# Conditioned top-6 mixture-of-experts feed-forward with a shared expert

A Trainium2 kernel in raw Bass, and a series of changes to it. Each change is traced through the code, then its result is given.

The first phase walks 16 chunks of 512 tokens: the tensor engine mixes `x`, applies `W2`, computes gate logits and the shared expert, while the scalar and vector engines split operands into high and low `F32R` parts, activate, route and merge the first 64 tokens of each expert. Rows with their scores go to the DRAM `table`, and the shared result plus residual goes to `out`. The second phase walks 32 expert pairs: gpsimd gathers 128 rows into `hg[q]`, the tensor engine runs both experts, the vector engine scales by score, and gpsimd scatter-adds into `out`. SBUF is laid out by hand with overlays, the eight PSUM banks are assigned by hand, and many buffers have two slots. Every engine has its own stream and its own `Fori` loops, and only explicit semaphore counts, most of them linear in the chunk or pair index, order them.

## The inputs

The reference program's inputs, by name, type and shape:

~~~text
x: float32 [128, 64, 512]
cond_1024: float32 [128, 256]
L0_cond_W3: float32 [256, 512]
L0_cond_b3: float32 [512]
L0_cond_W2: float32 [512, 512]
L0_cond_b2: float32 [512]
L0_ffn_gate_w: float32 [64, 512]
L0_ffn_w_gate: float32 [64, 512, 352]
L0_ffn_w_up: float32 [64, 512, 352]
L0_ffn_w_down: float32 [64, 352, 512]
L0_ffn_sw_gate: float32 [512, 704]
L0_ffn_sw_up: float32 [512, 704]
L0_ffn_sw_down: float32 [704, 512]
~~~

## The kernel

This version passes the check below.

~~~python
import concourse.bass as bass
from concourse import mybir
from contextlib import ExitStack
from types import SimpleNamespace
F32 = mybir.dt.float32
F32R = mybir.dt.float32r
I32 = mybir.dt.int32
ALU = mybir.AluOpType
ACT = mybir.ActivationFunctionType
AX = mybir.AxisListType.X
P = 128
TOPK = 6
CAP = 64
EXP_UNDERFLOW = -87.3365447
TAKEN = 5.0
SENTINEL = 1.0
def adaln_moe_ffn_kernel(nc, x, cond, W3, b3, W2, b2, gate_w, w_gate, w_up, w_down,
                         sw_gate, sw_up, sw_down, out):
    B, N, D = x.shape
    T = B * N
    Q = cond.shape[1]
    E, _, I = w_gate.shape
    IS = sw_gate.shape[1]
    CH = 512
    NCH = T // CH
    J = CH // P
    KC = D // P
    QC = Q // P
    BPT = P // N
    BPC = CH // N
    NT = IS // P
    TAIL = IS - NT * P
    KT = NT + 1
    GT = 2 * NT + 1
    ROW = D + E
    IT = -(-I // P)
    ITAIL = I - (IT - 1) * P
    NP = E // 2
    NR = CAP // 8
    assert P == 2 * CAP and N == CAP and TAIL == P // 2 and B == P and NP * 2 == E and E == 64
    xf = x.rearrange("b n d -> (b n) d")
    of = out
    table = nc.dram_tensor("table", [T + CAP, ROW], F32, kind="Internal").ap()
    ctx = ExitStack()
    with ctx:
        arena_bytes = 207 * 1024 + 512
        arena = ctx.enter_context(nc.sbuf_tensor("arena", [P, arena_bytes // 4], F32))
        base = nc.sbuf_base - arena_bytes
        class Place:
            def __init__(self, at):
                self.at = at
            def __call__(self, name, shape, dt=F32):
                n = 4
                for s in shape[1:]:
                    n *= s
                t = nc.alloc_sbuf_tensor_at(name, shape, dt, offset=self.at)
                self.at += -(-n // 32) * 32
                assert self.at <= base + arena_bytes, (name, self.at - base)
                return t
        def sem(name):
            return ctx.enter_context(nc.semaphore(name))
        fore = Place(base)
        w2h = fore("w2h", [P, KC, D], F32R)
        w2l = fore("w2l", [P, KC, D], F32R)
        guh = fore("guh", [P, KC, 2 * IS], F32R)
        gul = fore("gul", [P, KC, 2 * IS], F32R)
        xh = fore("xh", [P, 2, D], F32R)
        xl = fore("xl", [P, 2, D], F32R)
        xm = fore("xm", [P, 2, CH])
        xmh = fore("xmh", [P, KC, CH], F32R)
        xml = fore("xml", [P, KC, CH], F32R)
        aft = Place(base)
        wg = [aft(f"wg{s}", [P, 2, KC * I]) for s in range(2)]
        wu = [aft(f"wu{s}", [P, 2, KC * I]) for s in range(2)]
        wd = [aft(f"wd{s}", [P, 2, IT, D]) for s in range(2)]
        hg = [aft(f"hg{s}", [P, ROW]) for s in range(2)]
        hgt = [aft(f"hgt{s}", [P, KC, P]) for s in range(2)]
        esilu = [aft(f"esilu{s}", [P, IT, CAP]) for s in range(2)]
        eact = [aft(f"eact{s}", [P, IT, CAP]) for s in range(2)]
        ysc = [aft(f"ysc{s}", [P, D]) for s in range(2)]
        assert aft.at <= fore.at, (aft.at - base, fore.at - base)
        keep = Place(fore.at)
        sdh = keep("sdh", [P, KT, D], F32R)
        sdl = keep("sdl", [P, KT, D], F32R)
        gwh = keep("gwh", [P, KC, E], F32R)
        gwl = keep("gwl", [P, KC, E], F32R)
        hh = keep("hh", [P, KC, CH], F32R)
        hl = keep("hl", [P, KC, CH], F32R)
        h32 = keep("h32", [P, 2, CH])
        prod = keep("prod", [P, 2, CH])
        outst = keep("outst", [P, 2, D])
        hrow = keep("hrow", [P, J, ROW])
        qT = keep("qT", [P, KC, B])
        ident = keep("ident", [P, P])
        mixr = keep("mixr", [P, P], F32R)
        b2c = keep("b2c", [P, KC])
        b3c = keep("b3c", [P, KC])
        tokrank = keep("tokrank", [P, T // P])
        top = keep("top", [P, J, 8])
        pick = keep("pick", [P, J, 8])
        z = keep("z", [P, J, E])
        zx = keep("zx", [P, J, E + 2])
        marked = keep("marked", [P, J, E + 2])
        ez_at = keep.at
        ez = keep("ez", [P, J, E])
        ranks = keep("ranks", [P, J, E])
        ssum = keep("ssum", [P, J])
        rsum = keep("rsum", [P, J])
        cand = keep("cand", [E, CAP + CH])
        first = keep("first", [E, CAP])
        slot_no = keep("slot_no", [NP, P])
        firstp = keep("firstp", [NP, P])
        slotp = keep("slotp", [NP, P])
        idx_pair = keep("idx_pair", [P, NP], I32)
        idx_hi = keep("idx_hi", [CAP, NP], I32)
        gidx = [keep(f"gidx{s}", [P, 1], I32) for s in range(2)]
        sidx = [keep(f"sidx{s}", [CAP, 1], I32) for s in range(2)]
        x_at = keep.at
        x32 = keep("x32", [P, 2 * J * D])
        a_at = keep.at
        ah = keep("ah", [P, KT, CH], F32R)
        al = keep("al", [P, KT, CH], F32R)
        st = Place(a_at)
        stage = [st(f"stage{s}", [P, 4 * D]) for s in range(3)]
        assert st.at <= keep.at
        cs = Place(x_at + J * D * 4)
        w3s = cs("w3s", [P, QC, D])
        conds = cs("conds", [B, Q])
        condT = cs("condT", [P, QC, B])
        assert cs.at <= a_at
        gws = cs("gws", [E, D])
        assert cs.at <= a_at
        mix32 = Place(ez_at)("mix32", [P, P])
        zrows = hrow[0:CAP, 0, :]
        bank = [ctx.enter_context(nc.psum_tensor(f"bank{i}", [P, 512], F32)) for i in range(8)]
        names = """cond_loaded bias_loaded x_loaded zero_rows pads_stored gate_loaded
            consts_ident consts_mix mix32_ready mixr_ready condT_filled condT_ready q_filled q_ready
            gateT_filled gwh_ready gwl_ready stage_split_h stage_split_l slotno_ready presets
            xh_ready xl_ready xt_filled xm_ready xmh_ready xml_ready
            cond_filled cond_taken hh_ready hl_ready rows_filled rows_taken
            logits_filled route_step z_ready exp_ready ranks_ready scores_ready table_stored
            ranksT_filled merge_step
            gu_filled silu_ready prod_ready ah_ready al_ready down_filled down_taken
            rank_step slots_filled slots_ready idx_copied
            rowsT_filled rowsT_ready egate_filled esilu_ready eact_ready edown_filled y_ready
            scattered passed""".split()
        stage_loaded = [sem(f"stage_loaded{s}") for s in range(3)]
        out_stored = [sem(f"out_stored{s}") for s in range(2)]
        gathered = [sem(f"gathered{s}") for s in range(2)]
        wgu_loaded = [sem(f"wgu_loaded{s}") for s in range(2)]
        wd_loaded = [sem(f"wd_loaded{s}") for s in range(2)]
        s = SimpleNamespace(**{n: sem(n) for n in names})
        def wait(eng, semaphore, value):
            if isinstance(value, int) and value <= 0:
                return
            eng.wait_ge(semaphore, value)
        def of_slot(each, p, q):
            return each // 2 * p + each - each // 2 * q
        def wait_apart(eng, semaphore, value):
            if isinstance(value, int):
                wait(eng, semaphore, value)
            else:
                eng.wait_ge(semaphore, value)
                eng.sem_inc(s.passed, 1)
        w2v = W2.rearrange("(kc p) o -> p kc o", p=P)
        sgv = sw_gate.rearrange("(kc p) i -> p kc i", p=P)
        suv = sw_up.rearrange("(kc p) i -> p kc i", p=P)
        sdv = sw_down[0:NT * P, :].rearrange("(k p) o -> p k o", p=P)
        def stage_view(n, k, w):
            return stage[n % 3][:, 0:k * w].rearrange("p (k w) -> p k w", k=k)
        pieces = [([(w2v, stage_view(0, KC, D))], [(w2h[:, :, :], w2l[:, :, :], stage_view(0, KC, D))])]
        for src, at in ((sgv, 0), (suv, 1)):
            for k0 in (0, 2):
                v = stage_view(len(pieces), 2, IS)
                main = slice(at * NT * P, (at + 1) * NT * P)
                tail = slice(2 * NT * P + at * TAIL, 2 * NT * P + (at + 1) * TAIL)
                pieces.append(([(src[:, k0:k0 + 2, :], v)],
                               [(guh[:, k0:k0 + 2, main], gul[:, k0:k0 + 2, main], v[:, :, 0:NT * P]),
                                (guh[:, k0:k0 + 2, tail], gul[:, k0:k0 + 2, tail], v[:, :, NT * P:IS])]))
        v = stage_view(len(pieces), 3, D)
        pieces.append(([(sdv[:, 0:3, :], v)], [(sdh[:, 0:3, :], sdl[:, 0:3, :], v)]))
        v = stage_view(len(pieces), 3, D)
        pieces.append(([(sdv[:, 3:NT, :], v[:, 0:NT - 3, :]), (sw_down[NT * P:IS, :], v[0:TAIL, NT - 3, :])],
                       [(sdh[:, 3:NT, :], sdl[:, 3:NT, :], v[:, 0:NT - 3, :]),
                        (sdh[0:TAIL, NT, :], sdl[0:TAIL, NT, :], v[0:TAIL, NT - 3, :])]))
        splits_before = [sum(len(p[1]) for p in pieces[:n]) for n in range(len(pieces) + 1)]
        loads_before = [sum(len(p[0]) for q, p in enumerate(pieces[:n]) if q % 3 == (n - 1) % 3)
                        for n in range(1, len(pieces) + 1)]
        W2_SPLIT, GU_SPLIT, SD_SPLIT = splits_before[1], splits_before[5], splits_before[7]
        def x_tile(n, j):
            return x32[:, bass.ds((n % 2) * (J * D) + j * D, D)]
        def x_chunk(n):
            return x32[:, bass.ds((n % 2) * (J * D), J * D)]
        def xm_tile(t, j):
            return t[:, :, j * P:(j + 1) * P]
        block = ctx.enter_context(nc.Block())
        @block.sync
        def _(sp):
            def load_x(n):
                wait(sp, s.down_taken, J * (n - 1))
                sp.dma_start(x_chunk(n).rearrange("p (j d) -> p j d", j=J),
                             xf[bass.ds(n * CH, CH), :].rearrange("(j p) d -> p j d", p=P)).then_inc(s.x_loaded, 16)
            def store_rows(n):
                sp.wait_ge(s.q_ready, 1)
                sp.wait_ge(s.scores_ready, n + 1)
                sp.wait_ge(s.rows_taken, KC * (n + 1))
                sp.dma_start(table[bass.ds(n * CH, CH), :].rearrange("(j p) r -> p j r", p=P),
                             hrow[:, :, :]).then_inc(s.table_stored, 16)
            def store_out(c, j):
                sp.wait_ge(s.down_taken, J * c + j + 1)
                sp.dma_start(of[bass.ds(c * CH + j * P, P), :], outst[:, j % 2, :]).then_inc(out_stored[j % 2], 16)
            def chunk(c, last):
                if not last:
                    load_x(c + 1)
                store_rows(c)
                for j in range(J):
                    store_out(c, j)
            sp.dma_start(conds[:, :], cond).then_inc(s.cond_loaded, 16)
            sp.dma_start(w3s[:, :, :], W3.rearrange("(k p) o -> p k o", p=P)).then_inc(s.cond_loaded, 16)
            sp.dma_start(x32[:, 0:J * D].rearrange("p (j d) -> p j d", j=J),
                         xf[0:CH, :].rearrange("(j p) d -> p j d", p=P)).then_inc(s.x_loaded, 16)
            with nc.allow_non_contiguous_dma(reason="two vectors of 512 elements, once"):
                sp.dma_start(b3c[:, :], b3.rearrange("(k p) -> p k", p=P)).then_inc(s.bias_loaded, 16)
                sp.dma_start(b2c[:, :], b2.rearrange("(k p) -> p k", p=P)).then_inc(s.bias_loaded, 16)
            sp.dma_start(gws[:, :], gate_w).then_inc(s.gate_loaded, 16)
            sp.wait_ge(s.zero_rows, 1)
            sp.dma_start(table[T:T + CAP, :], zrows).then_inc(s.pads_stored, 16)
            sp.dma_start(of[T:T + CAP, :], zrows[:, 0:D]).then_inc(s.pads_stored, 16)
            for n, (loads, _) in enumerate(pieces):
                if n >= 3:
                    sp.wait_ge(s.stage_split_l, splits_before[n - 2])
                for src, dst in loads:
                    sp.dma_start(dst, src).then_inc(stage_loaded[n % 3], 16)
            sp.wait_ge(s.q_ready, 1)
            sp.wait_ge(s.gateT_filled, 1)
            sp.wait_ge(s.mixr_ready, 1)
            with sp.Fori(0, NCH - 1) as c:
                chunk(c, False)
            chunk(NCH - 1, True)
            def pairs(w, how, **kw):
                return w.rearrange(how, two=2, **kw)
            gv = pairs(w_gate, "(two e) (p kc) n -> e p two (kc n)", kc=KC)
            uv = pairs(w_up, "(two e) (p kc) n -> e p two (kc n)", kc=KC)
            dv = w_down.rearrange("(two e) i d -> e i two d", two=2)
            def load_pair(p, q, first_pair):
                wait(sp, s.egate_filled, 2 * (p - 1) if not first_pair else 0)
                sp.dma_start(wg[q][:, :, :], gv[bass.ds(p, 1)].rearrange("o p two n -> (o p) two n")).then_inc(wgu_loaded[q], 16)
                sp.dma_start(wu[q][:, :, :], uv[bass.ds(p, 1)].rearrange("o p two n -> (o p) two n")).then_inc(wgu_loaded[q], 16)
                wait(sp, s.edown_filled, 2 * (p - 1) if not first_pair else 0)
                for it in range(IT):
                    m = ITAIL if it == IT - 1 else P
                    sp.dma_start(wd[q][0:m, :, it, :],
                                 dv[bass.ds(p, 1), it * P:it * P + m].rearrange("o p two n -> (o p) two n")).then_inc(wd_loaded[q], 16)
            sp.wait_ge(s.gu_filled, GT * NCH)
            load_pair(0, 0, True)
            load_pair(1, 1, True)
            with sp.Fori(1, NP // 2) as i:
                for q in range(2):
                    load_pair(2 * i + q, q, False)
            for q in range(2):
                sp.wait_ge(out_stored[q], 32 * NCH)
            sp.wait_ge(s.table_stored, 16 * NCH)
            sp.wait_ge(s.pads_stored, 32)
            sp.wait_ge(s.scattered, 32 * NP)
        @block.gpsimd
        def _(pool):
            nc.gpsimd.memset(ident[:, :], 0.0).then_inc(s.consts_ident, 1)
            pool.wait_ge(s.consts_ident, 1)
            nc.gpsimd.affine_select(out=ident[:, :], in_=ident[:, :], compare_op=ALU.not_equal, fill=1.0, base=0,
                                    pattern=[[-1, P]], channel_multiplier=1).then_inc(s.consts_ident, 1)
            nc.gpsimd.iota(tokrank[:, :], pattern=[[-P, T // P]], base=T, channel_multiplier=-1,
                           allow_small_or_imprecise_dtypes=True).then_inc(s.slotno_ready, 1)
            nc.gpsimd.iota(slot_no[:, :], pattern=[[0, 2], [1, CAP]], base=0, channel_multiplier=0,
                           allow_small_or_imprecise_dtypes=True).then_inc(s.slotno_ready, 1)
            def gather(p, q):
                nc.gpsimd.tensor_copy(gidx[q][:, :], idx_pair[:, bass.ds(p, 1)])
                nc.gpsimd.tensor_copy(sidx[q][:, :], idx_hi[:, bass.ds(p, 1)]).then_inc(s.idx_copied, 1)
                wait(pool, s.y_ready, p - 1)
                wait_apart(pool, s.idx_copied, p + 1)
                nc.gpsimd.indirect_dma_start(
                    out=hg[q][:, :], out_offset=None, in_=table,
                    in_offset=bass.IndirectOffsetOnAxis(ap=gidx[q][:, :], axis=0)).then_inc(gathered[q], 16)
            def scatter(p, q):
                for e, idx in ((0, gidx[q][0:CAP, :]), (1, sidx[q][:, :])):
                    if e == 0:
                        pool.wait_ge(s.y_ready, p + 1)
                    wait_apart(pool, s.scattered, 32 * p + 16 * e)
                    nc.gpsimd.indirect_dma_start(
                        out=of, out_offset=bass.IndirectOffsetOnAxis(ap=idx, axis=0),
                        in_=ysc[q][e * CAP:(e + 1) * CAP, :], in_offset=None,
                        compute_op=ALU.add).then_inc(s.scattered, 16)
            pool.wait_ge(s.slots_ready, 1)
            pool.wait_ge(s.table_stored, 16 * NCH)
            pool.wait_ge(s.pads_stored, 32)
            pool.wait_ge(s.down_taken, J * NCH)
            for q in range(2):
                pool.wait_ge(out_stored[q], 32 * NCH)
            gather(0, 0)
            gather(1, 1)
            scatter(0, 0)
            with pool.Fori(0, NP // 2 - 1) as i:
                for q in range(2):
                    p = 2 * i + 1 + q
                    pool.wait_ge(s.scattered, 32 * p)
                    gather(p + 1, q)
                    scatter(p, 1 - q)
            scatter(NP - 1, 1)
            pool.wait_ge(s.scattered, 32 * NP)
        @block.scalar
        def _(act):
            def copy(o, i):
                return nc.scalar.activation(o, i, ACT.Copy)
            def split_x(n, j):
                if j == 0:
                    act.wait_ge(s.x_loaded, 16 * (n + 1))
                wait(act, s.xt_filled, J * n + j - 1)
                copy(xh[:, j % 2, :], x_tile(n, j)).then_inc(s.xh_ready, 1)
            def split_xm(n, j):
                if j == 0:
                    wait(act, s.cond_filled, KC * n)
                act.wait_ge(s.xm_ready, J * n + j + 1)
                copy(xm_tile(xmh, j), xm[:, j % 2, :].rearrange("p (k t) -> p k t", k=KC)).then_inc(s.xmh_ready, 1)
            def take_cond(n, oc):
                act.wait_ge(s.cond_filled, KC * n + oc + 1)
                if oc >= 2:
                    act.wait_ge(s.rows_filled, KC * n + oc - 1)
                    act.wait_ge(s.hl_ready, KC * n + oc - 1)
                else:
                    wait(act, s.rows_filled, KC * n)
                    wait(act, s.hl_ready, KC * n)
                if oc == 0:
                    wait(act, s.gu_filled, GT * n)
                nc.scalar.activation(h32[:, oc % 2, :], bank[5 + oc % 2][:, :], ACT.Relu,
                                     bias=b2c[:, oc:oc + 1]).then_inc(s.cond_taken, 1)
                act.wait_ge(s.cond_taken, KC * n + oc + 1)
                copy(hh[:, oc, :], h32[:, oc % 2, :]).then_inc(s.hh_ready, 1)
            def take_rows(n, oc):
                if oc == 0:
                    wait(act, s.table_stored, 16 * n)
                act.wait_ge(s.rows_filled, KC * n + oc + 1)
                copy(hrow[:, :, oc * P:(oc + 1) * P],
                     bank[2 * (oc % 2)][:, :].rearrange("p (j f) -> p j f", j=J)).then_inc(s.rows_taken, 1)
            def exp_scores(c):
                act.wait_ge(s.z_ready, c + 1)
                nc.scalar.activation(ez[:, :, :], z[:, :, :], ACT.Exp).then_inc(s.exp_ready, 1)
            def silu(c, i):
                t = min(2 * i, GT - 1)
                act.wait_ge(s.gu_filled, GT * c + t + 1)
                wait(act, s.al_ready, KT * c + max(i - 1, 0))
                m = TAIL if i == NT else P
                nc.scalar.activation(prod[0:m, i % 2, :], bank[t % 3][0:m, :], ACT.Silu).then_inc(s.silu_ready, 1)
            def split_a(c, i):
                if i == 0:
                    wait(act, s.down_filled, J * c)
                act.wait_ge(s.prod_ready, KT * c + i + 1)
                m = TAIL if i == NT else P
                copy(ah[0:m, i, :], prod[0:m, i % 2, :]).then_inc(s.ah_ready, 1)
            def chunk(c, last):
                n = c + 1
                silu(c, 0)
                if not last:
                    split_x(n, 0)
                    split_x(n, 1)
                exp_scores(c)
                silu(c, 1)
                split_a(c, 0)
                silu(c, 2)
                split_a(c, 1)
                if not last:
                    split_x(n, 2)
                    split_x(n, 3)
                    split_xm(n, 0)
                    split_xm(n, 1)
                silu(c, 3)
                split_a(c, 2)
                if not last:
                    split_xm(n, 2)
                    split_xm(n, 3)
                silu(c, 4)
                split_a(c, 3)
                silu(c, 5)
                split_a(c, 4)
                split_a(c, 5)
                if not last:
                    adaln(n)
            def adaln(n):
                take_cond(n, 0)
                take_cond(n, 1)
                take_rows(n, 0)
                take_cond(n, 2)
                take_rows(n, 1)
                take_cond(n, 3)
                take_rows(n, 2)
                take_rows(n, 3)
            act.wait_ge(s.mix32_ready, 1)
            copy(mixr[:, :], mix32[:, :]).then_inc(s.mixr_ready, 1)
            split_x(0, 0)
            split_x(0, 1)
            act.wait_ge(s.condT_filled, 1)
            copy(condT[:, :, :], bank[5][:, 0:QC * B].rearrange("p (k b) -> p k b", k=QC)).then_inc(s.condT_ready, 1)
            act.wait_ge(s.bias_loaded, 32)
            act.wait_ge(s.q_filled, 1)
            for fc in range(KC):
                last = nc.scalar.activation(qT[:, fc, :], bank[6][:, fc * B:(fc + 1) * B], ACT.Relu,
                                            bias=b3c[:, fc:fc + 1])
            last.then_inc(s.q_ready, 1)
            def split_piece(n):
                act.wait_ge(stage_loaded[n % 3], 16 * loads_before[n])
                for h_part, _, src in pieces[n][1]:
                    copy(h_part, src).then_inc(s.stage_split_h, 1)
            split_piece(0)
            for j in range(J):
                if j + 2 < J:
                    split_x(0, j + 2)
                split_xm(0, j)
            act.wait_ge(s.gateT_filled, 1)
            copy(gwh[:, :, :], bank[7][:, 0:KC * E].rearrange("p (k e) -> p k e", k=KC)).then_inc(s.gwh_ready, 1)
            split_piece(1)
            split_piece(2)
            split_piece(3)
            split_piece(4)
            act.wait_ge(s.pads_stored, 32)
            adaln(0)
            split_piece(5)
            split_piece(6)
            with act.Fori(0, NCH - 1) as c:
                chunk(c, False)
            chunk(NCH - 1, True)
            def take_rowsT(p, q):
                act.wait_ge(s.rowsT_filled, p + 1)
                wait(act, s.egate_filled, 2 * (p - 1))
                copy(hgt[q][:, :, :], bank[6 + q][:, :].rearrange("p (k t) -> p k t", k=KC)).then_inc(s.rowsT_ready, 1)
            def esilu_pair(p, q):
                for e in range(2):
                    act.wait_ge(s.egate_filled, 2 * p + e + 1)
                    wait(act, s.eact_ready, 2 * p)
                    g = bank[2 * e]
                    nc.scalar.activation(esilu[e][:, 0:IT - 1, :],
                                         g[:, 0:(IT - 1) * CAP].rearrange("p (i t) -> p i t", t=CAP), ACT.Silu)
                    nc.scalar.activation(esilu[e][0:ITAIL, IT - 1, :], g[0:ITAIL, (IT - 1) * CAP:IT * CAP],
                                         ACT.Silu).then_inc(s.esilu_ready, 1)
            take_rowsT(0, 0)
            esilu_pair(0, 0)
            take_rowsT(1, 1)
            esilu_pair(1, 1)
            with act.Fori(1, NP // 2) as i:
                for q in range(2):
                    p = 2 * i + q
                    take_rowsT(p, q)
                    esilu_pair(p, q)
        @block.vector
        def _(dve):
            def lower(o, full, high):
                return nc.vector.tensor_tensor(o, full, high.bitcast(F32), ALU.subtract)
            def split_x(n, j):
                dve.wait_ge(s.xh_ready, J * n + j + 1)
                lower(xl[:, j % 2, :], x_tile(n, j), xh[:, j % 2, :]).then_inc(s.xl_ready, 1)
            def take_xt(n, j):
                dve.wait_ge(s.xt_filled, J * n + j + 1)
                if j >= 2:
                    dve.wait_ge(s.xml_ready, J * n + j - 1)
                else:
                    wait(dve, s.xml_ready, J * n)
                nc.vector.tensor_tensor(
                    xm[:, j % 2, :].rearrange("p (k b t) -> p k b t", k=KC, b=BPT),
                    bank[3 + j % 2][:, :].rearrange("p (k b t) -> p k b t", k=KC, b=BPT),
                    qT[:, :, bass.ds(n * BPC + j * BPT, BPT)].unsqueeze(3).to_broadcast([P, KC, BPT, N]),
                    ALU.mult).then_inc(s.xm_ready, 1)
            def split_xm(n, j):
                dve.wait_ge(s.xmh_ready, J * n + j + 1)
                lower(xm_tile(xml, j), xm[:, j % 2, :].rearrange("p (k t) -> p k t", k=KC),
                      xm_tile(xmh, j)).then_inc(s.xml_ready, 1)
            def split_h(n, oc):
                dve.wait_ge(s.hh_ready, KC * n + oc + 1)
                lower(hl[:, oc, :], h32[:, oc % 2, :], hh[:, oc, :]).then_inc(s.hl_ready, 1)
            def product(c, i):
                t = min(2 * i + 1, GT - 1)
                dve.wait_ge(s.gu_filled, GT * c + t + 1)
                dve.wait_ge(s.silu_ready, KT * c + i + 1)
                m, up0 = (TAIL, TAIL) if i == NT else (P, 0)
                nc.vector.tensor_tensor(prod[0:m, i % 2, :], bank[t % 3][up0:up0 + m, :], prod[0:m, i % 2, :],
                                        ALU.mult).then_inc(s.prod_ready, 1)
            def split_a(c, i):
                dve.wait_ge(s.ah_ready, KT * c + i + 1)
                m = TAIL if i == NT else P
                lower(al[0:m, i, :], prod[0:m, i % 2, :], ah[0:m, i, :]).then_inc(s.al_ready, 1)
            def take_down(c, j):
                dve.wait_ge(s.down_filled, J * c + j + 1)
                wait(dve, out_stored[j % 2], 16 * (2 * c + j // 2))
                nc.vector.tensor_tensor(outst[:, j % 2, :], bank[3 + j % 2][:, :], x_tile(c, j),
                                        ALU.add).then_inc(s.down_taken, 1)
            ROUTE_STEPS = 6
            def route(c):
                lg = bank[7][:, 0:J * E].rearrange("p (j e) -> p j e", j=J)
                step = [ROUTE_STEPS * c]
                def link(op):
                    step[0] = step[0] + 1
                    op.then_inc(s.route_step, 1)
                    dve.wait_ge(s.route_step, step[0])
                wait_apart(dve, s.logits_filled, c + 1)
                for j in range(J):
                    op = nc.vector.max(top[:, j, :], lg[:, j, :])
                link(op)
                nc.vector.tensor_tensor(pick[:, :, 0:TOPK], top[:, :, 0:TOPK],
                                        top[:, :, 0:1].to_broadcast([P, J, TOPK]), ALU.subtract)
                link(nc.vector.tensor_tensor(z[:, :, :], lg, top[:, :, 0:1].to_broadcast([P, J, E]), ALU.subtract))
                nc.vector.tensor_scalar(zx[:, :, 0:E], z[:, :, :], EXP_UNDERFLOW, None, ALU.max).then_inc(s.z_ready, 1)
                nc.vector.tensor_scalar(pick[:, :, 0:TOPK], pick[:, :, 0:TOPK], EXP_UNDERFLOW, None,
                                        ALU.max).then_inc(s.route_step, 1)
                step[0] = step[0] + 1
                wait_apart(dve, s.route_step, step[0])
                for j in range(J):
                    op = nc.vector.match_replace(marked[:, j, :], pick[:, j, :], zx[:, j, :], TAKEN)
                link(op)
                for j in range(J):
                    op = nc.vector.tensor_scalar(ranks[:, j, :], marked[:, j, 0:E], TAKEN - 1.0,
                                                 tokrank[:, bass.ds(c * J + j, 1)], ALU.is_ge, ALU.mult)
                op.then_inc(s.ranks_ready, 1)
                dve.wait_ge(s.exp_ready, c + 1)
                link(nc.vector.reduce_sum(ssum[:, :], ez[:, :, :], AX))
                link(nc.vector.reciprocal(rsum[:, :], ssum[:, :]))
                wait(dve, s.table_stored, 16 * c)
                nc.vector.tensor_tensor(hrow[:, :, D:ROW], ez[:, :, :],
                                        rsum[:, :].unsqueeze(2).to_broadcast([P, J, E]),
                                        ALU.mult).then_inc(s.scores_ready, 1)
            MERGE_STEPS = 1 + 2 * NR
            def take_ranksT(c):
                dve.wait_ge(s.ranksT_filled, c + 1)
                nc.vector.tensor_copy(cand[:, CAP:CAP + CH], bank[7][0:E, :]).then_inc(s.merge_step, 1)
            def merge(c, r):
                eight = first[:, 8 * r:8 * r + 8]
                wait_apart(dve, s.merge_step, MERGE_STEPS * c + 1 + 2 * r)
                nc.vector.max(eight, cand[:, :]).then_inc(s.merge_step, 1)
                wait_apart(dve, s.merge_step, MERGE_STEPS * c + 2 + 2 * r)
                if r < NR - 1:
                    nc.vector.match_replace(cand[:, :], eight, cand[:, :], 0.0).then_inc(s.merge_step, 1)
                else:
                    nc.vector.tensor_copy(cand[:, 0:CAP], first[:, :]).then_inc(s.merge_step, 1)
            def chunk(c, last):
                n = c + 1
                route(c)
                product(c, 0)
                if not last:
                    split_x(n, 0)
                    split_x(n, 1)
                product(c, 1)
                split_a(c, 0)
                product(c, 2)
                split_a(c, 1)
                if not last:
                    split_x(n, 2)
                    split_x(n, 3)
                    take_xt(n, 0)
                    take_xt(n, 1)
                    split_xm(n, 0)
                    split_xm(n, 1)
                product(c, 3)
                split_a(c, 2)
                if not last:
                    take_xt(n, 2)
                    take_xt(n, 3)
                    split_xm(n, 2)
                    split_xm(n, 3)
                product(c, 4)
                split_a(c, 3)
                product(c, 5)
                split_a(c, 4)
                split_a(c, 5)
                take_ranksT(c)
                for r in range(KC):
                    merge(c, r)
                    if not last:
                        split_h(n, r)
                for j in range(J):
                    take_down(c, j)
                    merge(c, KC + j)
            nc.vector.memset(hrow[0:CAP, 0, :], 0.0).then_inc(s.zero_rows, 1)
            nc.vector.memset(cand[:, 0:CAP], 0.0).then_inc(s.presets, 1)
            nc.vector.memset(pick[:, :, TOPK:8], SENTINEL).then_inc(s.presets, 1)
            nc.vector.memset(zx[:, :, E:E + 2], SENTINEL).then_inc(s.presets, 1)
            nc.vector.memset(mix32[:, :], 0.0).then_inc(s.presets, 1)
            dve.wait_ge(s.presets, 4)
            for b in range(BPT):
                nc.vector.memset(mix32[b * N:(b + 1) * N, b * N:(b + 1) * N], 1.0).then_inc(s.presets, 1)
            dve.wait_ge(s.presets, 4 + BPT)
            dve.wait_ge(s.consts_ident, 2)
            nc.vector.scalar_tensor_tensor(out=mix32[:, :], in0=ident[:, :], scalar=float(N), in1=mix32[:, :],
                                           op0=ALU.mult, op1=ALU.add).then_inc(s.mix32_ready, 1)
            dve.wait_ge(s.slotno_ready, 2)
            split_x(0, 0)
            split_x(0, 1)
            def split_piece(n):
                for k, (_, l_part, src) in enumerate(pieces[n][1]):
                    dve.wait_ge(s.stage_split_h, splits_before[n] + k + 1)
                    high = pieces[n][1][k][0]
                    lower(l_part, src, high).then_inc(s.stage_split_l, 1)
            split_piece(0)
            dve.wait_ge(s.q_ready, 1)
            for j in range(J):
                if j + 2 < J:
                    take_xt(0, j)
                    split_x(0, j + 2)
                else:
                    take_xt(0, j)
                split_xm(0, j)
            dve.wait_ge(s.gwh_ready, 1)
            lower(gwl[:, :, :], bank[7][:, 0:KC * E].rearrange("p (k e) -> p k e", k=KC),
                  gwh[:, :, :]).then_inc(s.gwl_ready, 1)
            split_piece(1)
            split_piece(2)
            split_piece(3)
            split_piece(4)
            for oc in range(KC):
                split_h(0, oc)
            split_piece(5)
            split_piece(6)
            dve.wait_ge(s.pads_stored, 32)
            with dve.Fori(0, NCH - 1) as c:
                chunk(c, False)
            chunk(NCH - 1, True)
            done = [0]
            def link(op):
                done[0] += 1
                op.then_inc(s.rank_step, 1)
                dve.wait_ge(s.rank_step, done[0])
            for half in range(2):
                op = nc.vector.tensor_copy(firstp[:, half * CAP:(half + 1) * CAP], first[half * NP:(half + 1) * NP, :])
            link(op)
            link(nc.vector.scalar_tensor_tensor(out=slotp[:, :], in0=firstp[:, :], scalar=0.0, in1=slot_no[:, :],
                                                op0=ALU.is_equal, op1=ALU.mult))
            link(nc.vector.tensor_tensor(slotp[:, :], slotp[:, :], firstp[:, :], ALU.subtract))
            dve.wait_ge(s.slots_filled, 1)
            nc.vector.tensor_scalar(idx_pair[:, :], bank[5][:, 0:NP], float(T), None, ALU.add)
            nc.vector.tensor_scalar(idx_hi[:, :], bank[5][0:CAP, NP:2 * NP], float(T), None,
                                    ALU.add).then_inc(s.slots_ready, 1)
            def eproduct(p, q):
                for e in range(2):
                    dve.wait_ge(s.esilu_ready, 2 * p + e + 1)
                    wait(dve, s.edown_filled, 2 * p + e - 1)
                    u = bank[2 * e + 1]
                    nc.vector.tensor_tensor(eact[e][:, 0:IT - 1, :],
                                            u[:, 0:(IT - 1) * CAP].rearrange("p (i t) -> p i t", t=CAP),
                                            esilu[e][:, 0:IT - 1, :], ALU.mult)
                    nc.vector.tensor_tensor(eact[e][0:ITAIL, IT - 1, :], u[0:ITAIL, (IT - 1) * CAP:IT * CAP],
                                            esilu[e][0:ITAIL, IT - 1, :], ALU.mult).then_inc(s.eact_ready, 1)
            def scale_y(p, q):
                dve.wait_ge(s.edown_filled, 2 * (p + 1))
                wait(dve, s.scattered, 32 * (p - 1))
                for e in range(2):
                    rows = slice(e * CAP, (e + 1) * CAP)
                    op = nc.vector.tensor_scalar(ysc[q][rows, :], bank[4 + q][rows, :],
                                                 hg[q][rows, bass.ds(p + D + e * NP, 1)], None, ALU.mult)
                op.then_inc(s.y_ready, 1)
            eproduct(0, 0)
            scale_y(0, 0)
            eproduct(1, 1)
            scale_y(1, 1)
            with dve.Fori(1, NP // 2) as i:
                for q in range(2):
                    p = 2 * i + q
                    eproduct(p, q)
                    scale_y(p, q)
        @block.tensor
        def _(pe):
            def three(o, st_h, st_l, mv_h, mv_l, first_mm, last_mm):
                nc.tensor.matmul(o, st_h, mv_h, start=first_mm, stop=False)
                nc.tensor.matmul(o, st_h, mv_l, start=False, stop=False)
                return nc.tensor.matmul(o, st_l, mv_h, start=False, stop=last_mm)
            def mix_x(n, j):
                pe.wait_ge(s.xh_ready, J * n + j + 1)
                pe.wait_ge(s.xl_ready, J * n + j + 1)
                if j < 2:
                    wait(pe, s.down_taken, J * (n - 1))
                else:
                    pe.wait_ge(s.xm_ready, J * n + j - 1)
                for k in range(KC):
                    o = bank[3 + j % 2][:, k * P:(k + 1) * P]
                    nc.tensor.matmul(o, xh[:, j % 2, k * P:(k + 1) * P], mixr[:, :], start=True, stop=False)
                    op = nc.tensor.matmul(o, xl[:, j % 2, k * P:(k + 1) * P], mixr[:, :], start=False, stop=True)
                op.then_inc(s.xt_filled, 1)
            def cond_tile(n, oc):
                if oc == 0:
                    pe.wait_ge(s.xmh_ready, J * (n + 1))
                    pe.wait_ge(s.xml_ready, J * (n + 1))
                if oc >= 2:
                    pe.wait_ge(s.cond_taken, KC * n + oc - 1)
                else:
                    wait(pe, s.cond_taken, KC * n)
                for k in range(KC):
                    cols = slice(oc * P, (oc + 1) * P)
                    op = three(bank[5 + oc % 2][:, :], w2h[:, k, cols], w2l[:, k, cols], xmh[:, k, :], xml[:, k, :],
                               k == 0, k == KC - 1)
                op.then_inc(s.cond_filled, 1)
            def rows_tile(n, oc):
                pe.wait_ge(s.cond_taken, KC * n + oc + 1)
                if oc >= 2:
                    pe.wait_ge(s.rows_taken, KC * n + oc - 1)
                elif oc == 0:
                    wait(pe, s.prod_ready, KT * n)
                for j in range(J):
                    op = nc.tensor.transpose(bank[2 * (oc % 2)][:, j * P:(j + 1) * P],
                                             h32[:, oc % 2, j * P:(j + 1) * P], ident[:, :])
                op.then_inc(s.rows_filled, 1)
            def logits(n):
                pe.wait_ge(s.hh_ready, KC * (n + 1))
                pe.wait_ge(s.hl_ready, KC * (n + 1))
                wait(pe, s.merge_step, (2 * NR + 1) * (n - 1) + 1 if not (isinstance(n, int) and n == 0) else 0)
                for j in range(J):
                    for k in range(KC):
                        t = slice(j * P, (j + 1) * P)
                        op = three(bank[7][:, j * E:(j + 1) * E], hh[:, k, t], hl[:, k, t], gwh[:, k, :], gwl[:, k, :],
                                   k == 0, k == KC - 1)
                op.then_inc(s.logits_filled, 1)
            def gu_tile(c, t):
                if t == 0:
                    pe.wait_ge(s.hl_ready, KC * (c + 1))
                    pe.wait_ge(s.rows_taken, KC * (c + 1))
                    pe.wait_ge(s.prod_ready, KT * c) if not isinstance(c, int) or c else None
                if t >= 3:
                    u = t - 3
                    if u % 2 == 0:
                        pe.wait_ge(s.silu_ready, KT * c + u // 2 + 1)
                    else:
                        pe.wait_ge(s.prod_ready, KT * c + u // 2 + 1)
                i = t // 2
                cols = slice(2 * NT * P, 2 * IS) if t == GT - 1 else slice((t % 2) * NT * P + i * P, (t % 2) * NT * P + (i + 1) * P)
                for k in range(KC):
                    op = three(bank[t % 3][:, :], guh[:, k, cols], gul[:, k, cols], hh[:, k, :], hl[:, k, :],
                               k == 0, k == KC - 1)
                op.then_inc(s.gu_filled, 1)
            def ranksT(c):
                wait_apart(pe, s.ranks_ready, c + 1)
                for j in range(J):
                    op = nc.tensor.transpose(bank[7][0:E, j * P:(j + 1) * P], ranks[:, j, :], ident[:, :])
                op.then_inc(s.ranksT_filled, 1)
            def down_tile(c, j, last):
                if j == 0:
                    pe.wait_ge(s.ah_ready, KT * (c + 1))
                    pe.wait_ge(s.al_ready, KT * (c + 1))
                if j < 2:
                    pe.wait_ge(s.xm_ready, J * (c + 1) if last else J * (c + 2))
                    if last:
                        pe.wait_ge(s.down_taken, J * c)
                else:
                    pe.wait_ge(s.down_taken, J * c + j - 1)
                for k in range(KT):
                    m = TAIL if k == NT else P
                    t = slice(j * P, (j + 1) * P)
                    op = three(bank[3 + j % 2][:, :], ah[0:m, k, t], al[0:m, k, t], sdh[0:m, k, :], sdl[0:m, k, :],
                               k == 0, k == KT - 1)
                op.then_inc(s.down_filled, 1)
            def chunk(c, last):
                n = c + 1
                for t in range(GT):
                    gu_tile(c, t)
                    if not last and t == 5:
                        mix_x(n, 0)
                        mix_x(n, 1)
                    if not last and t == 7:
                        mix_x(n, 2)
                        mix_x(n, 3)
                ranksT(c)
                if not last:
                    adaln_head(n)
                down_tile(c, 0, last)
                if not last:
                    rows_tile(n, 3)
                down_tile(c, 1, last)
                if not last:
                    logits(n)
                down_tile(c, 2, last)
                down_tile(c, 3, last)
            def adaln_head(n):
                cond_tile(n, 0)
                cond_tile(n, 1)
                rows_tile(n, 0)
                cond_tile(n, 2)
                rows_tile(n, 1)
                cond_tile(n, 3)
                rows_tile(n, 2)
            pe.wait_ge(s.consts_ident, 2)
            pe.wait_ge(s.cond_loaded, 32)
            for k in range(QC):
                op = nc.tensor.transpose(bank[5][:, k * B:(k + 1) * B], conds[:, k * P:(k + 1) * P], ident[:, :])
            op.then_inc(s.condT_filled, 1)
            pe.wait_ge(s.condT_ready, 1)
            for fc in range(KC):
                for k in range(QC):
                    op = nc.tensor.matmul(bank[6][:, fc * B:(fc + 1) * B], w3s[:, k, fc * P:(fc + 1) * P],
                                          condT[:, k, :], start=(k == 0), stop=(k == QC - 1))
            op.then_inc(s.q_filled, 1)
            pe.wait_ge(s.gate_loaded, 16)
            for k in range(KC):
                op = nc.tensor.transpose(bank[7][:, k * E:(k + 1) * E], gws[:, k * P:(k + 1) * P], ident[0:E, 0:E])
            op.then_inc(s.gateT_filled, 1)
            pe.wait_ge(s.mixr_ready, 1)
            for j in range(J):
                mix_x(0, j)
            pe.wait_ge(s.q_ready, 1)
            pe.wait_ge(s.stage_split_l, W2_SPLIT)
            adaln_head(0)
            rows_tile(0, 3)
            pe.wait_ge(s.gwl_ready, 1)
            logits(0)
            pe.wait_ge(s.stage_split_l, SD_SPLIT)
            with pe.Fori(0, NCH - 1) as c:
                chunk(c, False)
            chunk(NCH - 1, True)
            pe.wait_ge(s.rank_step, 3)
            nc.tensor.transpose(bank[5][:, 0:NP], slotp[:, :], ident[0:NP, 0:NP])
            nc.tensor.transpose(bank[5][0:CAP, NP:2 * NP], slotp[:, CAP:P], ident[0:NP, 0:NP]).then_inc(s.slots_filled, 1)
            def rowsT(p, q):
                pe.wait_ge(gathered[q], of_slot(16, p, q))
                wait(pe, s.rowsT_ready, p - 1)
                v = hg[q][:, 0:D].rearrange("t (p k) -> t k p", k=KC)
                for k in range(KC):
                    op = nc.tensor.transpose(bank[6 + q][:, k * P:(k + 1) * P], v[:, k, :], ident[:, :])
                op.then_inc(s.rowsT_filled, 1)
            def egate(p, q, e):
                if e == 0:
                    pe.wait_ge(s.rowsT_ready, p + 1)
                    pe.wait_ge(wgu_loaded[q], of_slot(32, p, q))
                wait(pe, s.eact_ready, 2 * p)
                for w, b in ((wg[q], bank[2 * e]), (wu[q], bank[2 * e + 1])):
                    for it in range(IT):
                        m = ITAIL if it == IT - 1 else P
                        for k in range(KC):
                            op = nc.tensor.matmul(b[0:m, it * CAP:(it + 1) * CAP],
                                                  w[:, e, k * I + it * P:k * I + it * P + m],
                                                  hgt[q][:, k, e * CAP:(e + 1) * CAP],
                                                  start=(k == 0), stop=(k == KC - 1))
                op.then_inc(s.egate_filled, 1)
            def edown(p, q, e):
                pe.wait_ge(s.eact_ready, 2 * p + e + 1)
                if e == 0:
                    pe.wait_ge(wd_loaded[q], of_slot(16 * IT, p, q))
                    wait(pe, s.y_ready, p - 1)
                for it in range(IT):
                    m = ITAIL if it == IT - 1 else P
                    op = nc.tensor.matmul(bank[4 + q][e * CAP:(e + 1) * CAP, :], eact[e][0:m, it, :],
                                          wd[q][0:m, e, it, :], start=(it == 0), stop=(it == IT - 1))
                op.then_inc(s.edown_filled, 1)
            def pair(p, q, last):
                egate(p, q, 0)
                egate(p, q, 1)
                edown(p, q, 0)
                if not last:
                    rowsT(p + 1, 1 - q)
                edown(p, q, 1)
            rowsT(0, 0)
            pair(0, 0, False)
            pair(1, 1, False)
            with pe.Fori(1, NP // 2 - 1) as i:
                for q in range(2):
                    pair(2 * i + q, q, False)
            pair(NP - 2, 0, False)
            pair(NP - 1, 1, True)
_INS = ['x', 'cond_1024', 'L0_cond_W3', 'L0_cond_b3', 'L0_cond_W2', 'L0_cond_b2', 'L0_ffn_gate_w',
        'L0_ffn_w_gate', 'L0_ffn_w_up', 'L0_ffn_w_down', 'L0_ffn_sw_gate', 'L0_ffn_sw_up', 'L0_ffn_sw_down']
def kernel(**inputs):
    import numpy as _np
    import concourse.bacc as _bacc
    from concourse import mybir as _mybir
    from concourse.bass_utils import run_bass_kernel_spmd as _run
    nc = _bacc.Bacc("TRN2", target_bir_lowering=False, num_devices=1)
    arrays, args = {}, []
    for name in _INS:
        a = _np.ascontiguousarray(inputs[name])
        arrays[f"in_{name}_dram"] = a
        args.append(nc.dram_tensor(f"in_{name}_dram", a.shape, _mybir.dt.from_np(a.dtype), kind="ExternalInput").ap())
    b, n, d = inputs['x'].shape
    args.append(nc.dram_tensor("out_0_dram", (b * n + CAP, d), _mybir.dt.float32, kind="ExternalOutput").ap())
    adaln_moe_ffn_kernel(nc, *args)
    r = _run(nc, [arrays], core_ids=[0])
    return r.results[0]["out_0_dram"][:b * n].reshape(b, n, d)
~~~

## The check

Each version is built for the chip and then run in the instruction-level simulator with its race detector on. The run must end, and the outputs must be finite and agree with the reference within bounds. A version can fail by a data race (a PSUM bank conflict among them), a semaphore race, a deadlock, NaN or inf, wrong values, a read of memory that it has not written, or a refusal by the build. The simulator fills memory that was never written with NaN and refuses most reads of bytes that still belong to an earlier tile.

## Change 1, to the kernel above

~~~diff
--- before.py
+++ after.py
@@ -234,7 +234,8 @@
             sp.wait_ge(s.q_ready, 1)
             sp.wait_ge(s.gateT_filled, 1)
             sp.wait_ge(s.mixr_ready, 1)
-            with sp.Fori(0, NCH - 1) as c:
+            chunk(0, False)
+            with sp.Fori(1, NCH - 1) as c:
                 chunk(c, False)
             chunk(NCH - 1, True)
             def pairs(w, how, **kw):
@@ -423,7 +424,8 @@
             adaln(0)
             split_piece(5)
             split_piece(6)
-            with act.Fori(0, NCH - 1) as c:
+            chunk(0, False)
+            with act.Fori(1, NCH - 1) as c:
                 chunk(c, False)
             chunk(NCH - 1, True)
             def take_rowsT(p, q):
@@ -615,7 +617,8 @@
             split_piece(5)
             split_piece(6)
             dve.wait_ge(s.pads_stored, 32)
-            with dve.Fori(0, NCH - 1) as c:
+            chunk(0, False)
+            with dve.Fori(1, NCH - 1) as c:
                 chunk(c, False)
             chunk(NCH - 1, True)
             done = [0]
~~~

The change peels `chunk(0, False)` out of the loop on the sync, scalar and vector engines and starts their `Fori` at 1, while the tensor engine keeps `Fori(0, NCH - 1)`. Two things are to be checked: whether every wait that `wait` skips for an integer `c` of 0 guards nothing in the first chunk, and whether all four engines still run each chunk exactly once with matching semaphore counts.

With `c` = 0 the skipped waits are `down_taken` in `load_x(1)`, `al_ready` in `silu(0, 0)` and `silu(0, 1)`, `down_filled` in `split_a(0, 0)`, `table_stored` in `route(0)`, and `out_stored` in `take_down` for `j` 0 and 1. Each has target 0, which the loop form meets at once.

Their buffers have no earlier chunk, and the overlays are covered elsewhere. `x_chunk(1)` lies over `w3s`, `condT` and `gws`, which the `q_ready` and `gateT_filled` waits on sync release. `hrow` feeds the zero-row stores, which the vector engine's `pads_stored` wait covers. `ah` lies over `stage`; `split_a(0, 0)` waits for `prod_ready`, which the vector engine raises after waiting for `gu_filled`, and the tensor engine raises that behind its wait for `stage_split_l` at `SD_SPLIT`. So the skipped waits guard nothing.

`T` is 128 * 64 = 8192, so `NCH` is 16. The three engines run 1 + 14 + 1 chunks and the tensor engine 15 + 1. `Fori` belongs to one engine, and targets depend on the chunk number alone: the peeled call awaits `logits_filled` at 1, `route_step` at 3 and `merge_step` from 1. Apart from chunk 0's zero-target waits and its `s.passed` increments, which no line awaits, every increment and wait of 16 chunks occurs once, in the same order.

Verdict: it passes the check.

Result: the version passed the check.

## Change 2, to the kernel above

~~~diff
--- before.py
+++ after.py
@@ -458,9 +458,9 @@
             def take_xt(n, j):
                 dve.wait_ge(s.xt_filled, J * n + j + 1)
                 if j >= 2:
-                    dve.wait_ge(s.xml_ready, J * n + j - 1)
-                else:
-                    wait(dve, s.xml_ready, J * n)
+                    dve.wait_ge(s.xmh_ready, J * n + j - 1)
+                elif not isinstance(n, int) or n > 0:
+                    dve.wait_ge(s.xmh_ready, J * n)
                 nc.vector.tensor_tensor(
                     xm[:, j % 2, :].rearrange("p (k b t) -> p k b t", k=KC, b=BPT),
                     bank[3 + j % 2][:, :].rearrange("p (k b t) -> p k b t", k=KC, b=BPT),
@@ -497,7 +497,8 @@
                     step[0] = step[0] + 1
                     op.then_inc(s.route_step, 1)
                     dve.wait_ge(s.route_step, step[0])
-                wait_apart(dve, s.logits_filled, c + 1)
+                dve.wait_ge(s.presets, 4)
+                dve.wait_ge(s.logits_filled, c + 1)
                 for j in range(J):
                     op = nc.vector.max(top[:, j, :], lg[:, j, :])
                 link(op)
~~~

The change makes `take_xt` wait on `xmh_ready` instead of `xml_ready`, and replaces `wait_apart` on `logits_filled` in `route` with a `presets` wait and a plain wait. Two things are to be checked: whether `split_xm` has finished reading `xm[:, j % 2, :]` before `take_xt` overwrites it, and whether the loop-valued `logits_filled` wait still builds and holds back the first `max`.

`xm[:, j % 2, :]` has two readers: the scalar engine's `copy`, which raises `xmh_ready`, and the vector engine's `lower` in `split_xm`, which raises `xml_ready`. In `chunk` the vector order is `take_xt(n, 0)`, `take_xt(n, 1)`, `split_xm(n, 0)`, `split_xm(n, 1)`, `product(c, 3)`, `split_a(c, 2)`, `take_xt(n, 2)`. The last overwrites slot 0 after waiting for `xmh_ready` at 4n + 1, which proves only the scalar copy.

The other waits reach no further. `split_xm(n, 1)` waits for `xmh_ready` at 4n + 2, whose copy waited for `xm_ready` from `take_xt(n, 1)`, one instruction before `split_xm(n, 0)`. `ah_ready` in `split_a(c, 2)` leads back to `product(c, 2)` and, through the scalar engine's earlier wait for `xm_ready`, to the same `take_xt(n, 1)`, no further. So the write to `xm` is unordered against the read in `split_xm(n, 0)`. In the prologue `split_xm(0, 0)` precedes `take_xt(0, 1)`, so that chain covers it there.

The `logits_filled` wait keeps its target c + 1 in front of `max`, and `presets` is already 6; this place holds. On a chip three vector operations lie between read and overwrite, and the Trainium skill's VectorE page reports one enough for a same-engine read-after-write, so the rule known to be broken is the detector's.

Verdict: it fails with a data race.

Result: the version failed with a data race.

~~~text
RaceCondition: Single-core race (core 0)
WRITE(xm_55) without proper synchronization with prior op READ(xm_55) which is DVE instruction #68, but this WRITE is only synchronized with DVE instructions through #67.
Prior Instruction I-1016 : DVE TensorTensor wait:S[xmh_ready]>=R[DVE_tmp_941] out=[dt.float32r@xml_57_set:[[2048, 128], [512, 4], [1, 128]]] in=[dt.float32@xm_55_set:[[1024, 128], [1, 512]], dt.float32@xmh_56_set:[[2048, 128], [512, 4], [1, 128]]] op=AluOpType.subtract  update:S[xml_ready]++1
Current Instruction I-1028 : DVE TensorTensor out=[dt.float32@xm_55_set:[[1024, 128], [1, 512]]] in=[dt.float32@bank3_set:[[512, 128], [1, 512]], dt.float32@qT_84_set:R[DVE_tmp_1033][[512, 128], [128, 4], [1, 2], [0, 64]]] op=AluOpType.mult  update:S[xm_ready]++1
~~~

## Change 3, to the kernel above

~~~diff
--- before.py
+++ after.py
@@ -141,12 +141,11 @@
             logits_filled route_step z_ready exp_ready ranks_ready scores_ready table_stored
             ranksT_filled merge_step
             gu_filled silu_ready prod_ready ah_ready al_ready down_filled down_taken
-            rank_step slots_filled slots_ready idx_copied
+            rank_step slots_filled slots_ready idx_copied gathered
             rowsT_filled rowsT_ready egate_filled esilu_ready eact_ready edown_filled y_ready
             scattered passed""".split()
         stage_loaded = [sem(f"stage_loaded{s}") for s in range(3)]
         out_stored = [sem(f"out_stored{s}") for s in range(2)]
-        gathered = [sem(f"gathered{s}") for s in range(2)]
         wgu_loaded = [sem(f"wgu_loaded{s}") for s in range(2)]
         wd_loaded = [sem(f"wd_loaded{s}") for s in range(2)]
         s = SimpleNamespace(**{n: sem(n) for n in names})
@@ -154,8 +153,6 @@
             if isinstance(value, int) and value <= 0:
                 return
             eng.wait_ge(semaphore, value)
-        def of_slot(each, p, q):
-            return each // 2 * p + each - each // 2 * q
         def wait_apart(eng, semaphore, value):
             if isinstance(value, int):
                 wait(eng, semaphore, value)
@@ -279,7 +276,7 @@
                 wait_apart(pool, s.idx_copied, p + 1)
                 nc.gpsimd.indirect_dma_start(
                     out=hg[q][:, :], out_offset=None, in_=table,
-                    in_offset=bass.IndirectOffsetOnAxis(ap=gidx[q][:, :], axis=0)).then_inc(gathered[q], 16)
+                    in_offset=bass.IndirectOffsetOnAxis(ap=gidx[q][:, :], axis=0)).then_inc(s.gathered, 16)
             def scatter(p, q):
                 for e, idx in ((0, gidx[q][0:CAP, :]), (1, sidx[q][:, :])):
                     if e == 0:
@@ -440,14 +437,11 @@
                     nc.scalar.activation(esilu[e][0:ITAIL, IT - 1, :], g[0:ITAIL, (IT - 1) * CAP:IT * CAP],
                                          ACT.Silu).then_inc(s.esilu_ready, 1)
             take_rowsT(0, 0)
-            esilu_pair(0, 0)
-            take_rowsT(1, 1)
-            esilu_pair(1, 1)
-            with act.Fori(1, NP // 2) as i:
+            with act.Fori(0, NP // 2) as i:
                 for q in range(2):
                     p = 2 * i + q
-                    take_rowsT(p, q)
                     esilu_pair(p, q)
+                    take_rowsT(p + 1, 1 - q)
         @block.vector
         def _(dve):
             def lower(o, full, high):
@@ -810,7 +804,7 @@
             nc.tensor.transpose(bank[5][:, 0:NP], slotp[:, :], ident[0:NP, 0:NP])
             nc.tensor.transpose(bank[5][0:CAP, NP:2 * NP], slotp[:, CAP:P], ident[0:NP, 0:NP]).then_inc(s.slots_filled, 1)
             def rowsT(p, q):
-                pe.wait_ge(gathered[q], of_slot(16, p, q))
+                pe.wait_ge(s.gathered, 16 * (p + 1))
                 wait(pe, s.rowsT_ready, p - 1)
                 v = hg[q][:, 0:D].rearrange("t (p k) -> t k p", k=KC)
                 for k in range(KC):
@@ -819,7 +813,7 @@
             def egate(p, q, e):
                 if e == 0:
                     pe.wait_ge(s.rowsT_ready, p + 1)
-                    pe.wait_ge(wgu_loaded[q], of_slot(32, p, q))
+                    pe.wait_ge(wgu_loaded[q], 32 * ((p - q) // 2 + 1) if isinstance(p, int) else p * 16 + (32 - 16 * q))
                 wait(pe, s.eact_ready, 2 * p)
                 for w, b in ((wg[q], bank[2 * e]), (wu[q], bank[2 * e + 1])):
                     for it in range(IT):
@@ -833,7 +827,7 @@
             def edown(p, q, e):
                 pe.wait_ge(s.eact_ready, 2 * p + e + 1)
                 if e == 0:
-                    pe.wait_ge(wd_loaded[q], of_slot(16 * IT, p, q))
+                    pe.wait_ge(wd_loaded[q], 16 * IT * ((p - q) // 2 + 1) if isinstance(p, int) else p * (8 * IT) + (16 * IT - 8 * IT * q))
                     wait(pe, s.y_ready, p - 1)
                 for it in range(IT):
                     m = ITAIL if it == IT - 1 else P
~~~

The change merges the two `gathered` semaphores into one, writes out the `of_slot` targets, and rolls the scalar engine's expert pairs into one loop that calls `take_rowsT(p + 1, 1 - q)` after `esilu_pair`. Two things are to be checked: whether `s.gathered` at `16 * (p + 1)` proves that gather `p` has fully landed in `hg[q]`, and whether every `take_rowsT` has a matching `rowsT`.

`gather(0, 0)` and `gather(1, 1)` stand back to back on gpsimd. Before its DMA, `gather(1, 1)` has `wait(pool, s.y_ready, p - 1)`, which is 0 and skipped, and a wait for `idx_copied` at 2, which index copies raise. Neither waits for gather 0's data, so both DMAs can be in flight, each adding 16 to `s.gathered`. `rowsT(0, 0)` waits for 16 * (0 + 1) = 16 and then transposes `hg[0]`.

The Trainium skill's DMA page says that 16 engines each post +1 as their share lands, and that a later transfer on the same semaphore can fill the count. Ten increments from gather 0 and six from gather 1 also make 16. The wait therefore does not prove that `hg[0]` is filled.

`NP` is 32. The scalar engine calls `take_rowsT` once before the loop and twice in each of 16 trips, 33 calls, the last waiting for `rowsT_filled` at 33. The tensor engine runs `rowsT(0, 0)` and one more in each of 31 pairs, 32 in all. That is a second fault, a deadlock, but it lies after the last pair, while the semaphore race stands at the first `rowsT`.

Verdict: it fails with a semaphore race.

Result: the version failed with a semaphore race.

~~~text
SemaphoreRace: PE (I-2274) waits for semaphore $162 gathered >= 16, which can be met by Pool (I-328) (incremented it to 16) and also by Pool (I-334) (incremented it to 32): on hardware the wait may pass after either.
~~~

## Change 4, to the kernel above

~~~diff
--- before.py
+++ after.py
@@ -141,7 +141,7 @@
             logits_filled route_step z_ready exp_ready ranks_ready scores_ready table_stored
             ranksT_filled merge_step
             gu_filled silu_ready prod_ready ah_ready al_ready down_filled down_taken
-            rank_step slots_filled slots_ready idx_copied
+            rank_step slots_filled slots_ready idx_copied gathered
             rowsT_filled rowsT_ready egate_filled esilu_ready eact_ready edown_filled y_ready
             scattered passed""".split()
         stage_loaded = [sem(f"stage_loaded{s}") for s in range(3)]
@@ -279,7 +279,7 @@
                 wait_apart(pool, s.idx_copied, p + 1)
                 nc.gpsimd.indirect_dma_start(
                     out=hg[q][:, :], out_offset=None, in_=table,
-                    in_offset=bass.IndirectOffsetOnAxis(ap=gidx[q][:, :], axis=0)).then_inc(gathered[q], 16)
+                    in_offset=bass.IndirectOffsetOnAxis(ap=gidx[q][:, :], axis=0)).then_inc(s.gathered, 16)
             def scatter(p, q):
                 for e, idx in ((0, gidx[q][0:CAP, :]), (1, sidx[q][:, :])):
                     if e == 0:
@@ -325,9 +325,9 @@
                 if oc >= 2:
                     act.wait_ge(s.rows_filled, KC * n + oc - 1)
                     act.wait_ge(s.hl_ready, KC * n + oc - 1)
-                else:
-                    wait(act, s.rows_filled, KC * n)
-                    wait(act, s.hl_ready, KC * n)
+                elif not isinstance(n, int) or n > 0:
+                    act.wait_ge(s.rows_filled, KC * n)
+                    act.wait_ge(s.hl_ready, KC * n)
                 if oc == 0:
                     wait(act, s.gu_filled, GT * n)
                 nc.scalar.activation(h32[:, oc % 2, :], bank[5 + oc % 2][:, :], ACT.Relu,
@@ -440,14 +440,11 @@
                     nc.scalar.activation(esilu[e][0:ITAIL, IT - 1, :], g[0:ITAIL, (IT - 1) * CAP:IT * CAP],
                                          ACT.Silu).then_inc(s.esilu_ready, 1)
             take_rowsT(0, 0)
-            esilu_pair(0, 0)
-            take_rowsT(1, 1)
-            esilu_pair(1, 1)
-            with act.Fori(1, NP // 2) as i:
+            with act.Fori(0, NP // 2) as i:
                 for q in range(2):
                     p = 2 * i + q
-                    take_rowsT(p, q)
                     esilu_pair(p, q)
+                    take_rowsT(p + 1, 1 - q)
         @block.vector
         def _(dve):
             def lower(o, full, high):
@@ -810,7 +807,7 @@
             nc.tensor.transpose(bank[5][:, 0:NP], slotp[:, :], ident[0:NP, 0:NP])
             nc.tensor.transpose(bank[5][0:CAP, NP:2 * NP], slotp[:, CAP:P], ident[0:NP, 0:NP]).then_inc(s.slots_filled, 1)
             def rowsT(p, q):
-                pe.wait_ge(gathered[q], of_slot(16, p, q))
+                pe.wait_ge(s.gathered, 16 * (p + 1))
                 wait(pe, s.rowsT_ready, p - 1)
                 v = hg[q][:, 0:D].rearrange("t (p k) -> t k p", k=KC)
                 for k in range(KC):
@@ -819,7 +816,7 @@
             def egate(p, q, e):
                 if e == 0:
                     pe.wait_ge(s.rowsT_ready, p + 1)
-                    pe.wait_ge(wgu_loaded[q], of_slot(32, p, q))
+                    pe.wait_ge(wgu_loaded[q], 32 * ((p - q) // 2 + 1) if isinstance(p, int) else p * 16 + (32 - 16 * q))
                 wait(pe, s.eact_ready, 2 * p)
                 for w, b in ((wg[q], bank[2 * e]), (wu[q], bank[2 * e + 1])):
                     for it in range(IT):
@@ -833,7 +830,7 @@
             def edown(p, q, e):
                 pe.wait_ge(s.eact_ready, 2 * p + e + 1)
                 if e == 0:
-                    pe.wait_ge(wd_loaded[q], of_slot(16 * IT, p, q))
+                    pe.wait_ge(wd_loaded[q], 16 * IT * ((p - q) // 2 + 1) if isinstance(p, int) else p * (8 * IT) + (16 * IT - 8 * IT * q))
                     wait(pe, s.y_ready, p - 1)
                 for it in range(IT):
                     m = ITAIL if it == IT - 1 else P
~~~

The change counts all gathers on one `s.gathered`, writes out the `of_slot` targets, respells a guard in `take_cond`, and loops the scalar engine's expert pairs with `take_rowsT(p + 1, 1 - q)` last. Two things are to be checked: whether every `take_rowsT` wait on `rowsT_filled` is matched by a `rowsT`, and whether `s.gathered` at `16 * (p + 1)` proves that gather `p` filled `hg[q]`.

`NP` is 32, so `Fori(0, NP // 2)` makes 16 trips with two `take_rowsT` calls each; with `take_rowsT(0, 0)` that is 33. The tensor engine raises `rowsT_filled` in `rowsT(0, 0)` and in the 31 pairs whose `last` is False, 32 times. The final call has `p + 1` = 32 and waits for 33, which never comes. This place fails, but only after all 32 pairs have passed `esilu_pair`.

On gpsimd, `gather(1, 1)` follows `gather(0, 0)` with no wait on its data: `y_ready` at 0 is skipped and `idx_copied` at 2 counts index copies. Both DMAs now raise `s.gathered` by 16, while `rowsT(0, 0)` waits for 16 before reading `hg[0]`. By the Trainium skill's DMA page, completion comes as separate +1 posts from 16 engines, so posts of gather 1 can stand in for missing posts of gather 0. The value 16 names neither transfer, and `hg[0]` may be incomplete.

The respelled guard in `take_cond` skips only `n` = 0, as `wait` did. The wait in `rowsT(0, 0)` opens the expert phase, so this semaphore race is met before the missing `rowsT`.

Verdict: it fails with a semaphore race.

Result: the version failed with a semaphore race.

~~~text
SemaphoreRace: PE (I-2274) waits for semaphore $164 gathered >= 16, which can be met by Pool (I-328) (incremented it to 16) and also by Pool (I-334) (incremented it to 32): on hardware the wait may pass after either.
~~~
